# Transformer block: three attention phases and a GELU MLP, last attention gated

A Trainium2 kernel in raw Bass, and a series of changes to it. Each change is traced through the code, then its result is given.

The kernel runs 16 row tiles through attention phases A and B, a tanh-form GELU MLP, and a third attention phase D whose output is scaled by a tanh gate; each phase adds to a residual stream kept in DRAM. Every engine has its own hand-ordered program, and counting semaphores are the only order between engines. In an attention step for item g, PE computes scores for g, transposes the probabilities of g - 1 and multiplies item g - 2 by its values, while it also projects halves of the next pair into PSUM banks `U_BANK` and `U_BANK + 1`. ACT and DVE evacuate those halves, DVE masks and takes maxima, ACT exponentiates, and SP spreads the transposed row sums through DRAM. Projection weights and inputs are split into high and low parts so that the reduced-precision matmul keeps fp32 accuracy.

## The inputs

The reference program's inputs, by name, type and shape:

~~~text
x: float32 [16, 128, 512]
ctx_2048: float32 [16, 128, 512]
mask_1x1xSxS2_fc1: float32 [1, 1, 128, 128]
mask_Bx1xSxS2_ff1: float32 [16, 1, 128, 128]
mask_BxS2_bf1: bool [16, 128]
L0_xattn_ln1_s: float32 [512]
L0_xattn_ln1_b: float32 [512]
L0_xattn_w_qkv: float32 [512, 1536]
L0_xattn_b_qkv: float32 [1536]
L0_xattn_w_ao: float32 [512, 512]
L0_xattn_b_ao: float32 [512]
L0_xattn_ln2_s: float32 [512]
L0_xattn_ln2_b: float32 [512]
L0_xattn_w_q: float32 [512, 512]
L0_xattn_b_q: float32 [512]
L0_xattn_w_kv: float32 [512, 1024]
L0_xattn_b_kv: float32 [1024]
L0_xattn_w_co: float32 [512, 512]
L0_xattn_b_co: float32 [512]
L0_xattn_ln3_s: float32 [512]
L0_xattn_ln3_b: float32 [512]
L0_xattn_w1: float32 [512, 2048]
L0_xattn_b1: float32 [2048]
L0_xattn_w2: float32 [2048, 512]
L0_xattn_b2: float32 [512]
L1_xattn_Wq: float32 [512, 512]
L1_xattn_Wk: float32 [512, 512]
L1_xattn_Wv: float32 [512, 512]
L1_xattn_Wo: float32 [512, 512]
L1_xattn_ln_gamma: float32 [512]
L1_xattn_ln_beta: float32 [512]
L1_xattn_gate: float32 [1]
~~~

## The kernel

This version passes the check below. Parts that the changes do not touch are left out, as marked.

~~~python
from collections import namedtuple
from contextlib import ExitStack
import concourse.bass as bass
from concourse import mybir
NB, T, H = 16, 128, 512
NH, HD = 16, 32
KC = H // 128
GB = 2
GT = GB * T
NG = NB // GB
FF = 4 * H
NPAIR = FF // 256
SLOTS = 8
STG = 4
EPS = 1e-5
SCALE = float(HD) ** -0.5
GELU_A, GELU_C = 0.044715, 0.7978845608028654
A, B, D = 0, 1, 2
UNITS = (dict(q=0, k=1, v=2, o=3), dict(q=4, k=5, v=6, o=7), dict(k=16, v=17, q=18, o=19))
W1_UNIT = [8, 10, 12, 14]
W2_UNIT = [9, 11, 13, 15]
COL = dict(ln1_s=0, ln1_b=4, ln2_s=8, ln2_b=12, ln3_s=16, ln3_b=20, lna_s=24, lna_b=28,
           A_q=32, A_k=36, B_q=40, B_k=44, b1=48)
NCOL = 48 + FF // 128
LN_NAME = ("ln1", "ln2", "ln3", "lna")
ROW = dict(A_v=0, A_o=1, B_v=2, B_o=3, C_o=4)
ROW_SLOT = dict(A_v=0, A_o=1, B_v=0, B_o=1, C_o=0)
HALVES = ([("q", 0), ("q", 1), ("k", 0), ("k", 1), ("v", 0), ("v", 1)],
# ... lines 29 to 34 left out
def mlp_fill(q):
    return ln_fill(2, q, (q + 1) % 2)
# ... lines 37 to 72 left out
STEPS = [attention_steps(p) for p in (A, B, D)]
# ... lines 74 to 76 left out
FILLS = ([ln_fill(0, 0, 0), ln_fill(0, 1, 1)] + [s.fill for p in (A, B) for s in STEPS[p] if s.fill]
         + [mlp_fill(q) for q in range(1, NG)] + [ln_fill(3, 0, 1), raw_fill(D, 0, 0), ln_fill(3, 1, 1)]
         + [s.fill for s in STEPS[D] if s.fill])
BEFORE = dict(zip(FILLS[1:], FILLS))
STEP_FILLS = ({s.fill for p in (A, B, D) for s in STEPS[p] if s.fill} | {ln_fill(3, 1, 1)}) - {FILLS[2]}
CHUNKS = [(u, c) for u in (2, 0, 1, 3) for c in range(KC)]
CHUNKS += [_s.weight for _s in STEPS[A] + STEPS[B] if _s.weight]
LATE = {14: [(11, 2), (12, 3), (12, 0), (12, 1)], 15: [(12, 2), (11, 3), (13, 0), (13, 1)],
# ... lines 85 to 87 left out
HI_COUNT = {key: n + 1 for n, key in enumerate(CHUNKS)}
LO_BY_DVE = [(u, c) for u in (2, 0) for c in range(KC)] + [(1, 0), (1, 1)]
LO_BY_DVE += [(u, c) for u in (16, 17, 18) for c in range(KC)]
LO_COUNT = {key: n + 1 for n, key in enumerate(k for k in CHUNKS if k not in LO_BY_DVE)}
LO_COUNT_DVE = {key: n + 1 for n, key in enumerate(LO_BY_DVE)}
STAGED = [[] for _ in range(STG)]
STAGE_OF = {}
# ... lines 95 to 112 left out
_ORDER = [(A, 0, n) for n in (4, 5, 0, 1, 2, 3)]
# ... lines 114 to 117 left out
HALF_COUNT = {u: n + 1 for n, u in enumerate(_ORDER)}
PLACE = {u: n for p in (A, B, D) for s in STEPS[p] for n, u in enumerate(s.units) if u}
# ... lines 120 to 127 left out
LAST_SPLITS = {2: (16, 0), 3: (16, 2), 4: (17, 0), 5: (17, 2), 6: (18, 0), 7: (18, 2)}
def qk_count(phase, q, n):
    return 32 * phase + 4 * q + (n if phase == A or n < 2 else n - 2) + 1
def build(nc, x, enc, mask_a, mask_b, mask_d, weights, columns, rows, gate, ident_in, out):
    f32, f32r, u8 = mybir.dt.float32, mybir.dt.float32r, mybir.dt.uint8
    ALU, ACT, AX = mybir.AluOpType, mybir.ActivationFunctionType, mybir.AxisListType
    pe, dve, act, pool, sp = nc.tensor, nc.vector, nc.scalar, nc.gpsimd, nc.sync
    with ExitStack() as ctx:
        def sb(name, shape, dt=f32):
            return ctx.enter_context(nc.sbuf_tensor(name, shape, dt))
        def sem(name):
            return ctx.enter_context(nc.semaphore(name))
# ... lines 140 to 168 left out
        ps = ctx.enter_context(nc.psum_tensor("psum", [128, 8, 512], f32))
        S_BANK, F_BANK, T_BANK, U_BANK = 0, 2, 4, 6
        spread = nc.dram_tensor("row_sums_spread", (4, KC * T), f32, kind="Internal").ap()
        xs = [x] + [nc.dram_tensor(f"stream{n}", (NB * T, H), f32, kind="Internal").ap() for n in (1, 2, 3)] + [out]
# ... lines 173 to 208 left out
        s_sq = sem("hidden_squared")
        s_th = sem("tanh")
        s_wlod = sem("w_lo_by_dve")
        s_stat = sem("ln_statistics")
# ... lines 213 to 225 left out
        s_clo = sem("ctx_lo")
        s_v = sem("v_out")
        s_x = sem("stream_updated")
        s_in = sem("tanh_argument")
        s_gy = sem("gelu_twice")
        s_ghi = sem("gelu_hi")
        s_glo = sem("gelu_lo")
        s_power = sem("minus_half_set")
        s_rstd0 = sem("ln_rstd_of_first_tile")
# ... lines 235 to 238 left out
        s_resb = sem("residual_plus_bias")
        heads = lambda v: v.rearrange("p (h n) -> p h n", n=T)
        hidden_x, hidden_w = (v[:, :, :, :].rearrange("p g c n -> p (g c n)") for v in (qT, kT))
        hx = lambda n: hidden_x[:, 512 * (n % 4):512 * (n % 4) + 512]
        hw = lambda n: hidden_w[:, 512 * (n % 4):512 * (n % 4) + 512]
        slot_of = lambda unit: unit % SLOTS
        def item(st):
            return 16 * st.phase + st.b
        def row_sum_bank(g):
            return U_BANK if sums_late(g) else U_BANK + 1
        def sums_late(g):
            return g in (0, 28, 32, 44)
        def out_bank(g):
            return U_BANK if g == 47 else U_BANK + 1
        def fill_bank(fill):
            return F_BANK if fill in STEP_FILLS else T_BANK
        def source(fill):
            if fill.ln is None:
                return enc if fill.phase == B else xs[3]
            return (x, xs[1], xs[2], enc)[fill.ln]
        def bias_row(name):
            return rows[ROW[name]:ROW[name] + 1, :].to_broadcast([128, H])
        def sp_program():
            def load_tiles(fill):
# ... lines 263 to 285 left out
            def store_residual(slot, count, stream, row):
                sp.wait_ge(s_x, count)
                sp.dma_start(xs[stream][bass.ds(row * T, T), :], res[:, slot, :]).then_inc(s_store[slot], 16)
            def load_mask(phase, b):
# ... lines 290 to 293 left out
                else:
                    if b >= 2:
                        sp.wait_ge(s_mb, 16 + b - 1)
                    sp.dma_start(mrow[:, p, :], mask_d[:, bass.ds(b * T, T)].to_broadcast([128, T])).then_inc(s_mask[p], 16)
            def store_row_sums(g):
                sp.wait_ge(s_rc, g + 1)
                if g:
                    sp.wait_ge(s_rsp, 64 * g)
                sp.dma_start(spread.rearrange("j (c n) -> (j c) n", c=KC), rsumT[:, :]).then_inc(s_rst, 16)
            def spread_row_sums(g):
                sp.wait_ge(s_rst, 16 * (g + 1))
                if g:
                    sp.wait_ge(s_clo, 2 * g)
                for j in range(4):
                    sp.dma_start(ctxn[32 * j:32 * j + 32, :], spread[j:j + 1, :].to_broadcast([32, KC * T])).then_inc(s_rsp, 16)
            def load_stream(g):
                load_residual(g % 2, g // 2 + (8 if g >= 32 else 0), g // 16 + (g >= 32), g % 16)
            def store_stream(g):
                store_residual(g % 2, g + 1 + (16 if g >= 32 else 0), g // 16 + 1 + (g >= 32), g % 16)
            def step(st):
                g = item(st)
                if st.ends and g not in (2, 34):
                    store_stream(g - 3)
                if st.ends:
                    load_stream(g - 2)
                if st.weight:
                    load_chunk(st.weight)
                if st.phase != A and st.b < NB - 1:
                    load_mask(st.phase, st.b + 1)
                if st.phase == B and st.b >= 14:
                    load_chunk(LATE[st.b][3])
                if st.prev:
                    store_row_sums(g - 1)
                    spread_row_sums(g - 1)
                if st.ahead and g > 0:
                    load_tiles(st.ahead)
                if st.phase == B and st.b >= 13:
                    for chunk in LATE[st.b + 1][:3]:
                        load_chunk(chunk)
# ... lines 333 to 348 left out
            load_tiles(FILLS[2])
            for st in STEPS[A]:
                step(st)
                if st.b == 13:
                    sp.wait_ge(s_v, 16)
                    sp.dma_start(brow[:, ROW_SLOT["B_v"], :], bias_row("B_v")).then_inc(s_row, 16)
            load_mask(B, 0)
            for st in STEPS[B]:
                step(st)
                if st.b == 1:
                    sp.wait_ge(s_resb, 16)
                    sp.dma_start(brow[:, ROW_SLOT["B_o"], :], bias_row("B_o")).then_inc(s_row, 16)
            load_tiles(mlp_fill(1))
            load_stream(30)
            load_chunk(LATE[NB][3])
            store_stream(29)
            store_row_sums(31)
            spread_row_sums(31)
            load_stream(31)
            store_stream(30)
            store_stream(31)
            sp.wait_ge(s_v, 32)
            sp.dma_start(brow[:, ROW_SLOT["C_o"], :], bias_row("C_o")).then_inc(s_row, 16)
            for c in (2, 3):
                load_chunk((13, c))
            for g in range(NG):
                for jp in range(5 if g == 0 else 0, NPAIR):
                    if jp == 0:
                        for t in range(GB):
# ... lines 378 to 390 left out
                load_residual(t, 16 + NG - 1, 2, GB * (NG - 1) + t)
            for c in range(KC):
                load_chunk((19, c))
            for t in range(GB):
                store_residual(t, 32 + 2 * (NG - 1) + t + 1, 3, GB * (NG - 1) + t)
            load_mask(D, 0)
            load_tiles(STEPS[D][0].fill)
            for st in STEPS[D]:
                step(st)
            load_stream(46)
            store_stream(45)
            load_stream(47)
            store_stream(46)
            store_stream(47)
            for p in range(2):
                sp.wait_ge(s_store[p], 16 * 32)
        def pe_program():
            def half_out(phase, q, n):
                name, half = HALVES[phase][n]
                if name != "v":
                    pe.wait_ge(s_qk, qk_count(phase, q, n))
                elif phase == D:
                    pe.wait_ge(s_va, 2 * q + half + 1)
                else:
                    pe.wait_ge(s_v, 16 * phase + 2 * q + half + 1)
            def project(phase, q, n, bank, parts=(0, 1)):
                name, half = HALVES[phase][n]
                unit = UNITS[phase][name]
# ... lines 419 to 454 left out
            def scores(g, before):
                phase, q, half, gp = g // 16, (g % 16) // 2, g % 2, (g // 2) % 2
                pe.wait_ge(s_qk, 32 * phase + 4 * q + 4)
                if g % 16 or phase == B:
                    pe.wait_ge(s_masked, 2 * g)
                if before:
                    fill_out(before)
                if g == 32:
                    pe.wait_ge(s_x, 48)
                tk = slice(T * half, T * half + T)
                for c in range(KC):
                    for j in range(4):
                        r = slice(32 * j, 32 * j + 32)
                        mm = pe.matmul(ps[:, S_BANK + j, T * c:T * c + T], qT[r, gp, c, tk], kT[r, gp, c, tk],
                                       start=True, stop=True)
                mm.then_inc(s_scores, 1)
            def fill_out(fill):
                if fill.ln is None:
                    pe.wait_ge(s_rlo, 2 * fill.n + 2)
                else:
                    pe.wait_ge(s_y, fill.n + 1)
            def transpose_prob(g, c, before):
                bank = T_BANK + c % 2
                if g == 47:
                    pe.wait_ge(s_scaled, c + 1)
                else:
                    pe.wait_ge(s_exp, 4 * g + c + 1)
                if c >= 2:
                    if c % 2 == 0:
                        pe.wait_ge(s_pta, 2 * g + 1)
                    else:
                        pe.wait_ge(s_ptd, 2 * g + 1)
                elif before:
                    fill_out(before)
                else:
                    pe.wait_ge(s_cx, 2 * (g - 1) + c + 1)
                for j in range(4):
                    s = T * (4 * c + j)
                    mm = pe.transpose(ps[:, bank, T * j:T * j + T], prob[:, g % 2, s:s + T], ident[:, :])
                mm.then_inc(s_tr, 1)
            def stream_out(g):
                pe.wait_ge(s_x, g + 1 if g < 32 else g + 17)
            def row_sums(g):
                pe.wait_ge(s_rt, g + 1)
                if sums_late(g):
                    half_out(*STEPS[g // 16][g % 16 + 1].units[0])
                elif g in (1, 33):
                    half_out(g // 16, 1, 4)
                else:
                    stream_out(g - 2)
                pe.transpose(ps[0:NH, row_sum_bank(g), 0:T], rtotal[:, g % 2, :], ident[:, :]).then_inc(s_r, 1)
            def row_sums_out(g):
                pe.wait_ge(s_rc, g + 1)
            def times_v(g):
                phase, q, gp, half = g // 16, (g % 16) // 2, (g // 2) % 2, g % 2
                pe.wait_ge(s_pta, 2 * g + 2)
                pe.wait_ge(s_ptd, 2 * g + 2)
                if phase == D:
                    pe.wait_ge(s_va, 2 * q + half + 1)
                else:
                    pe.wait_ge(s_v, 16 * phase + 2 * q + half + 1)
                for c in range(KC):
                    for j in range(4):
                        h = 4 * c + j
                        mm = pe.matmul(ps[32 * j:32 * j + 32, T_BANK + c // 2, T * c:T * c + T], vv[:, gp, half, h * HD:h * HD + HD],
                                       prob[:, g % 2, T * h:T * h + T], start=True, stop=True)
                    mm.then_inc(s_pv, 1)
            def fill_transpose(fill, before):
                if fill == ln_fill(3, 1, 1):
                    pe.wait_ge(s_x, 32 + 2 * (NG - 1))
                elif fill in STEP_FILLS:
                    pe.wait_ge(s_masked, 2 * before + 2)
                elif isinstance(before, Fill):
                    fill_out(before)
                elif before is not None:
                    pe.wait_ge(s_cx, 2 * before + 2)
                for t in range(GB):
# ... lines 532 to 569 left out
            def w2(p):
# ... lines 571 to 576 left out
                for t in range(GB):
                    acc = 2 * (1 - g % 2) + t
                    if j == 0:
                        if g == 0:
                            pe.wait_ge(s_masked, 64)
                        elif g > 1:
                            pe.wait_ge(s_x, 32 + 2 * (g - 2) + t + 1)
                    n = 0
                    for e in range(2):
# ... lines 586 to 591 left out
            def w1_bank_free(p):
# ... lines 593 to 596 left out
                elif p == 5:
                    pe.wait_ge(s_x, 32)
                else:
                    pe.wait_ge(s_hx, p - 1)
            def step(i, st):
                phase, b = st.phase, st.b
                g = item(st)
                steps = STEPS[phase]
                was = steps[i - 1] if i else (STEPS[A][-1] if phase == B else None)
                late = sums_late(g - 1)
                if st.ends:
                    times_v(g - 2)
                if g == 32:
                    scores(g, ln_fill(3, 1, 1))
                else:
                    scores(g, was.fill if was and was.fill in STEP_FILLS else None)
                if was and (was.units[2] or was.units[0]):
                    half_out(*(was.units[2] or was.units[0]))
                project(*st.units[0], U_BANK)
                if late:
                    if st.ends:
                        stream_out(g - 3)
                    project(*st.units[1], U_BANK + 1)
                if g == 0:
                    fill_transpose(st.fill, FILLS[1])
                if st.prev:
                    row_sums(g - 1)
                    transpose_prob(g - 1, 0, {1: FILLS[2], 33: raw_fill(D, 0, 0)}.get(g))
                    transpose_prob(g - 1, 1, {1: FILLS[2], 33: raw_fill(D, 0, 0)}.get(g))
                if st.fill and g:
                    fill_transpose(st.fill, g)
                if not late:
                    if st.prev:
                        row_sums_out(g - 1)
                    project(*st.units[1], U_BANK + 1)
                if st.prev:
                    transpose_prob(g - 1, 2, None)
                    transpose_prob(g - 1, 3, None)
                if st.units[2]:
                    half_out(*st.units[0])
                    if late:
                        row_sums_out(g - 1)
                    project(*st.units[2], U_BANK)
                if st.ends:
                    half_out(*st.units[1])
                    project_out(g - 2)
            def last_steps_of_b():
                for b in (14, 15):
                    g, unit = 16 + b, (B, 7, b - 12)
                    times_v(g - 2)
                    scores(g, mlp_fill(0) if b == 14 else None)
                    if b == 14:
                        row_sums_out(28)
                    w1_bank_free(2 * b - 28)
                    w1(2 * b - 28)
                    row_sums(g - 1)
                    transpose_prob(g - 1, 0, None)
                    transpose_prob(g - 1, 1, None)
                    row_sums_out(g - 1)
                    project(*unit, U_BANK + 1)
                    transpose_prob(g - 1, 2, None)
                    transpose_prob(g - 1, 3, None)
# ... lines 659 to 666 left out
                transpose_prob(31, 1, None)
                row_sums_out(31)
                project_out(30)
                transpose_prob(31, 2, None)
                transpose_prob(31, 3, None)
                w1_bank_free(4)
                w1(4)
                times_v(31)
                w2(1)
                project_out(31)
            def last_steps_of_d():
                times_v(44)
                scores(46, None)
                row_sums_out(44)
                project(D, 7, 2, U_BANK)
                row_sums(45)
                transpose_prob(45, 0, None)
                transpose_prob(45, 1, None)
                transpose_prob(45, 2, None)
                transpose_prob(45, 3, None)
                half_out(D, 7, 5)
                row_sums_out(45)
                project_out(44)
                times_v(45)
                scores(47, None)
                half_out(D, 7, 2)
                project(D, 7, 3, U_BANK)
                row_sums(46)
                transpose_prob(46, 0, None)
                transpose_prob(46, 1, None)
                row_sums_out(46)
                project_out(45)
                transpose_prob(46, 2, None)
# ... lines 700 to 709 left out
            def warm_up(times):
                for k in range(times):
                    pe.transpose(ps[:, U_BANK + 1, 128 * (k % 4):128 * (k % 4) + 128], ident[:, :], ident[:, :])
            def first_values():
                def product(t, a, w, c, first, last):
                    return pe.matmul(ps[:, U_BANK + t, :], a[:, 0, c, T * t:T * t + T], w[:, 2, c, :], start=first, stop=last)
                for t in range(GB):
                    pe.wait_ge(s_fhi, t + 1)
# ... lines 718 to 787 left out
        def act_program():
            def split(chunk):
                unit, c = chunk
                slot = slot_of(unit)
                buf, n = STAGE_OF[chunk]
                act.wait_ge(s_raw[buf], 16 * n)
                if c == 0 or unit in (12, 13, 14):
                    slot_free(unit)
                act.activation(whi[:, slot, c, :], raw[:, buf, :], ACT.Copy).then_inc(s_whi, 1)
# ... lines 797 to 809 left out
            def qk_out(phase, q, n):
# ... lines 811 to 826 left out
                ins.then_inc(s_qk, 1)
            def v_out(q, n):
                half = HALVES[D][n][1]
                bank = U_BANK + unit_bank(D, q, n)
                turn = 16 + q
                act.wait_ge(s_half, half_count(D, q, n))
                act.wait_ge(s_pv, 4 * (2 * (turn - 2) + half + 1))
                act.activation(vv[:, q % 2, half, :], ps[:, bank, :], ACT.Copy).then_inc(s_va, 1)
            def half_out(phase, q, n):
                if HALVES[phase][n][0] != "v":
                    qk_out(phase, q, n)
                elif phase == D:
                    v_out(q, n)
            def prob_out(g, c):
                act.wait_ge(s_tr, 4 * g + c + 1)
                act.activation(prob[:, g % 2, 512 * c:512 * c + 512], ps[:, T_BANK, :], ACT.Copy).then_inc(s_pta, 1)
            def exps(g, quarter, part=None):
                par = g % 2
                P = prob[:, par, :]
                act.wait_ge(s_max, 2 * g + quarter // 2 + 1)
                if quarter == 0 and g >= 2:
                    act.wait_ge(s_rt, g - 1)
                for s in range(4 * quarter + (2 if part == 1 else 0), 4 * quarter + (2 if part == 0 else 4)):
                    ins = act.activation(P[:, T * s:T * s + T], P[:, T * s:T * s + T], ACT.Exp,
                                         bias=negmax[:, par, s:s + 1], accum_out=total[:, par, s:s + 1])
                if part != 0:
                    ins.then_inc(s_exp, 1)
            def row_sums_out(g):
                act.wait_ge(s_r, g + 1)
                if g:
                    act.wait_ge(s_rst, 16 * g)
                act.activation(rsumT[:, :], ps[0:NH, row_sum_bank(g), 0:T], ACT.Copy).then_inc(s_rc, 1)
            def context_hi(g, h):
                half = slice(256 * h, 256 * h + 256)
                if g == 47:
                    act.wait_ge(s_pv, 4 * g + 2 * h + 2)
                else:
                    act.wait_ge(s_cx, 2 * g + h + 1)
                if g == 32:
                    act.wait_ge(s_w2, NG * NPAIR)
                elif g:
                    act.wait_ge(s_o, g)
                act.activation(chi[:, 0, half], ps[:, T_BANK + h, half] if g == 47 else ctxn[:, half], ACT.Copy).then_inc(s_chi, 1)
# ... lines 870 to 892 left out
            def fill_out(fill):
                if fill.ln is None:
                    fill_hi(fill)
                else:
                    fill_scale(fill)
            def tanh(p):
                act.wait_ge(s_in, p + 1)
                act.activation(hw(p), hw(p), ACT.Tanh, scale=GELU_A * GELU_C).then_inc(s_th, 1)
            def hidden_out(p):
                jp, bank = p % NPAIR, U_BANK + hidden_bank(p)
                act.wait_ge(s_h, p + 1)
                if p == 0:
# ... lines 905 to 914 left out
                act.wait_ge(s_hx, p + 1)
                if p >= 4:
                    act.wait_ge(s_glo, p - 3)
                act.activation(hw(p), hx(p), ACT.Square).then_inc(s_sq, 1)
            def step(st):
                g = item(st)
                if st.ends:
                    context_hi(g - 2, 0)
                    context_hi(g - 2, 1)
                late = sums_late(g - 1)
                if st.prev and not late:
                    row_sums_out(g - 1)
                half_out(*st.units[0])
                if late and not st.ends:
                    half_out(*st.units[1])
                if late:
                    row_sums_out(g - 1)
                if st.prev:
                    prob_out(g - 1, 0)
                if st.fill:
                    fill_out(st.fill)
                if not st.prev or not st.units[2]:
                    half_out(*st.units[1])
                exps(g, 0)
                if not st.prev:
                    half_out(*st.units[2])
                if st.ends and st.units[2]:
                    half_out(*st.units[1])
                if st.prev:
                    prob_out(g - 1, 2)
                exps(g, 1)
                if st.prev and st.units[2]:
                    half_out(*st.units[2])
                exps(g, 2)
                exps(g, 3)
                if g == 1:
                    split(STEPS[A][0].weight)
                if st.weight and g:
                    split(st.weight)
            def last_steps_of_b():
                for b in (14, 15):
# ... lines 956 to 958 left out
                    for chunk in LATE[b][:3]:
                        split(chunk)
                    row_sums_out(g - 1)
                    prob_out(g - 1, 0)
                    hidden_out(2 * b - 28)
# ... lines 964 to 969 left out
                    split(LATE[b][3])
                    tanh(b - 14)
                context_hi(30, 0)
                context_hi(30, 1)
                for chunk in LATE[NB][:2]:
                    split(chunk)
                row_sums_out(31)
                prob_out(31, 0)
                tanh(2)
                split(LATE[NB][2])
                prob_out(31, 2)
# ... lines 981 to 984 left out
            def last_steps_of_d():
                context_hi(44, 0)
                context_hi(44, 1)
                row_sums_out(45)
                prob_out(45, 0)
                exps(46, 0)
                prob_out(45, 2)
                exps(46, 1)
                half_out(D, 7, 2)
                exps(46, 2)
                exps(46, 3)
                context_hi(45, 0)
                context_hi(45, 1)
                row_sums_out(46)
                prob_out(46, 0)
                exps(47, 0)
                half_out(D, 7, 3)
                prob_out(46, 2)
                exps(47, 1)
                context_hi(46, 0)
                exps(47, 2)
                context_hi(46, 1)
                exps(47, 3)
                prob_out(47, 0)
                prob_out(47, 2)
                context_hi(47, 0)
                context_hi(47, 1)
# ... lines 1012 to 1034 left out
                split((3, c))
            act.wait_ge(s_const, 48)
            act.wait_ge(s_table, 1)
            act.activation(gatec[:, 1:2], gatec[:, 0:1], ACT.Tanh).then_inc(s_tanh, 1)
            for phase in (A, B):
                for st in STEPS[phase]:
                    if phase == A or st.b < 14:
                        step(st)
            last_steps_of_b()
            tanh(3)
            split((13, 2))
            split((13, 3))
            for p in range(5, NG * NPAIR):
                g, jp = divmod(p, NPAIR)
                tanh(p - 1)
                hidden_out(p)
                if jp == (5 if g == 0 else 4):
                    fill_scale(mlp_fill(g + 1) if g < NG - 1 else ln_fill(3, 0, 1))
                if (g, jp) == (0, 6):
                    for c in range(KC):
                        split((15, c))
                if g == NG - 1 and jp in LAST_SPLITS:
# ... lines 1057 to 1059 left out
            fill_hi(raw_fill(D, 0, 0))
            tanh(NG * NPAIR - 1)
            half_out(D, 0, 0)
            half_out(D, 0, 1)
# ... lines 1064 to 1066 left out
            for c in range(KC):
                split((19, c))
            for st in STEPS[D]:
                if st.b < 14:
                    step(st)
            last_steps_of_d()
        def dve_program():
            def split(chunk):
                unit, c = chunk
                slot = slot_of(unit)
                buf, n = STAGE_OF[chunk]
                dve.wait_ge(s_whi, HI_COUNT[chunk])
                dve.tensor_tensor(wlo[:, slot, c, :], raw[:, buf, :], whi[:, slot, c, :].bitcast(f32),
                                  ALU.subtract).then_inc(s_wlod, 1)
            def statistics(fill):
                n = fill.n
                for t in range(GB):
                    dve.wait_ge(s_lnx[t], 16 * (n + 1))
                    if n:
                        dve.wait_ge(s_xhat, 2 * n)
                    dve.bn_stats(stats[:, t, :], lnx[:, t, :]).then_inc(s_stat, 1)
                dve.wait_ge(s_stat, 4 * n + 2)
                for t in range(GB):
                    dve.bn_aggr(mv[:, t, :], stats[:, t, :]).then_inc(s_stat, 1)
            def normalise(fill):
                dve.wait_ge(s_rstd, 2 * fill.n + 2)
                for t in range(GB):
                    dve.tensor_scalar(lnx[:, t, :], lnx[:, t, :], mv[:, t, 0:1], rstd[:, t:t + 1],
                                      ALU.subtract, ALU.mult).then_inc(s_xhat, 1)
# ... lines 1096 to 1137 left out
            def mask_scores(g, h):
                phase, b, par = g // 16, g % 16, g % 2
                P = prob[:, par, :]
# ... lines 1141 to 1151 left out
            def row_max(g, h):
# ... lines 1153 to 1159 left out
                dve.tensor_reduce(negmax[:, par, 8 * h:8 * h + 8], heads(prob[:, par, 1024 * h:1024 * h + 1024]),
                                  AX.X, ALU.max, negate=True).then_inc(s_max, 1)
            def inverse_sums(g):
                par = g % 2
                dve.wait_ge(s_exp, 4 * g + 4)
# ... lines 1165 to 1168 left out
            def prob_out(g, c):
                dve.wait_ge(s_tr, 4 * g + c + 1)
                dve.tensor_copy(prob[:, g % 2, 512 * c:512 * c + 512], ps[:, T_BANK + 1, :]).then_inc(s_ptd, 1)
            def context(g, h):
                half = slice(256 * h, 256 * h + 256)
                dve.wait_ge(s_pv, 4 * g + 2 * h + 2)
                dve.wait_ge(s_rsp, 64 * (g + 1))
                dve.tensor_tensor(ctxn[:, half], ps[:, T_BANK + h, half], ctxn[:, half], ALU.mult).then_inc(s_cx, 1)
            def context_lo(g, h):
                half = slice(256 * h, 256 * h + 256)
                dve.wait_ge(s_chi, 2 * g + h + 1)
                dve.tensor_tensor(clo[:, 0, half], ps[:, T_BANK + h, half] if g == 47 else ctxn[:, half],
                                  chi[:, 0, half].bitcast(f32), ALU.subtract).then_inc(s_clo, 1)
            def v_out(phase, q, n):
                name, half = HALVES[phase][n]
                if name != "v" or phase == D:
                    return
                bank = U_BANK + unit_bank(phase, q, n)
                turn = 8 * phase + q
                dve.wait_ge(s_half, half_count(phase, q, n))
                if turn >= 2:
                    dve.wait_ge(s_pv, 4 * (2 * (turn - 2) + half + 1))
                if phase == B and q == 0:
                    dve.wait_ge(s_row, 16)
                dve.tensor_tensor(vv[:, q % 2, half, :], ps[:, bank, :], brow[:, ROW_SLOT["AB"[phase] + "_v"], :],
                                  ALU.add).then_inc(s_v, 1)
            def stream(g):
                par = g % 2
                dve.wait_ge(s_o, g + 1)
                if g // 16 == D:
                    dve.wait_ge(s_res[par], 16 * (g // 2 + 1 + 8))
                    dve.scalar_tensor_tensor(res[:, par, :], ps[:, out_bank(g), :], gatec[:, 1:2], res[:, par, :],
                                             ALU.mult, ALU.add).then_inc(s_x, 1)
                else:
                    dve.wait_ge(s_resb, g + 1)
                    dve.tensor_tensor(res[:, par, :], ps[:, U_BANK + 1, :], res[:, par, :], ALU.add).then_inc(s_x, 1)
            def gelu_hi(p):
                dve.wait_ge(s_th, p + 1)
                dve.scalar_tensor_tensor(hw(p), hw(p), 1.0, hx(p), ALU.add, ALU.mult).then_inc(s_gy, 1)
                dve.wait_ge(s_gy, p + 1)
                if p == 3:
                    dve.wait_ge(s_o, 32)
                elif p in (1, 2):
                    dve.wait_ge(s_w2, p)
                elif p:
                    dve.wait_ge(s_w2, p - 1)
                dve.tensor_scalar(chi[:, gelu_buffer(p), :], hw(p), 0.5, None, ALU.mult).then_inc(s_ghi, 1)
            def gelu_lo(p):
                dve.wait_ge(s_ghi, p + 1)
                dve.scalar_tensor_tensor(clo[:, gelu_buffer(p), :], hw(p), 0.5, chi[:, gelu_buffer(p), :].bitcast(f32),
                                         ALU.mult, ALU.subtract).then_inc(s_glo, 1)
            def tanh_argument(p):
                dve.wait_ge(s_sq, p + 1)
                dve.scalar_tensor_tensor(hw(p), hw(p), 1.0 / GELU_A, hx(p), ALU.add, ALU.mult).then_inc(s_in, 1)
            def mlp_out(g):
                for t in range(GB):
                    dve.wait_ge(s_w2, NPAIR * (g + 1))
                    dve.wait_ge(s_resb, 32 + 2 * g + t + 1)
                    dve.tensor_tensor(res[:, t, :], ps[:, 2 * (1 - g % 2) + t, :], res[:, t, :], ALU.add).then_inc(s_x, 1)
            def scale_rows(g, quarter):
                par = g % 2
                hs = slice(4 * quarter, 4 * quarter + 4)
                P = heads(prob[:, par, 512 * quarter:512 * quarter + 512])
# ... lines 1232 to 1235 left out
                dve.wait_ge(s_rq, quarter + 1)
                dve.tensor_tensor(P, P, rtotal[:, par, hs].unsqueeze(2).to_broadcast([128, 4, T]), ALU.mult).then_inc(s_scaled, 1)
            def step(st):
                phase, b, g = st.phase, st.b, item(st)
                if st.ends:
                    context(g - 2, 0)
                    context(g - 2, 1)
                make_mask_bias(g)
                mask_scores(g, 0)
                if st.ends:
                    inverse_sums(g - 1)
                mask_scores(g, 1)
                if st.prev and not st.ends:
                    inverse_sums(g - 1)
                if st.ends:
                    context_lo(g - 2, 0)
                    context_lo(g - 2, 1)
                if st.prev:
                    prob_out(g - 1, 1)
                v_out(*st.units[0])
                row_max(g, 0)
                if st.fill and st.fill.ln is None:
                    fill_split(st.fill)
                row_max(g, 1)
                if st.fill and st.fill.ln is not None:
                    fill_split(st.fill)
                if st.prev:
                    prob_out(g - 1, 3)
                v_out(*st.units[1])
                if st.units[2]:
                    v_out(*st.units[2])
                if st.ahead and st.ahead.ln is not None:
                    statistics(st.ahead)
                    normalise(st.ahead)
                if st.ends:
                    stream(g - 2)
            def last_steps_of_b():
                for b in (14, 15):
                    g = 16 + b
                    context(g - 2, 0)
                    context(g - 2, 1)
                    make_mask_bias(g)
                    mask_scores(g, 0)
                    mask_scores(g, 1)
                    inverse_sums(g - 1)
                    context_lo(g - 2, 0)
                    context_lo(g - 2, 1)
                    prob_out(g - 1, 1)
                    row_max(g, 0)
                    row_max(g, 1)
                    prob_out(g - 1, 3)
                    v_out(B, 7, b - 12)
                    if b == 15:
                        gelu_hi(0)
                        gelu_lo(0)
                    tanh_argument(b - 14)
                    stream(g - 2)
                context(30, 0)
                context(30, 1)
                inverse_sums(31)
                context_lo(30, 0)
                context_lo(30, 1)
                prob_out(31, 1)
                tanh_argument(2)
                gelu_hi(1)
                gelu_lo(1)
                stream(30)
                prob_out(31, 3)
                tanh_argument(3)
                context(31, 0)
                context(31, 1)
                context_lo(31, 0)
                context_lo(31, 1)
                gelu_hi(2)
                gelu_lo(2)
                stream(31)
                gelu_hi(3)
                gelu_lo(3)
                tanh_argument(4)
            def last_steps_of_d():
                context(44, 0)
                context(44, 1)
                make_mask_bias(46)
                mask_scores(46, 0)
                row_max(46, 0)
                mask_scores(46, 1)
                row_max(46, 1)
                inverse_sums(45)
                context_lo(44, 0)
                context_lo(44, 1)
# ... lines 1326 to 1334 left out
                row_max(47, 1)
                inverse_sums(46)
                context_lo(45, 0)
                context_lo(45, 1)
# ... lines 1339 to 1391 left out
            dve.wait_ge(s_avrow, 16)
            v_out(A, 0, 4)
            v_out(A, 0, 5)
            statistics(FILLS[1])
            normalise(FILLS[1])
# ... lines 1397 to 1406 left out
            dve.wait_ge(s_tanh, 1)
            dve.wait_ge(s_wlo, LO_COUNT[1, KC - 1])
            for phase in (A, B):
                for st in STEPS[phase]:
                    if phase == A or st.b < 14:
                        step(st)
            last_steps_of_b()
            statistics(mlp_fill(1))
            normalise(mlp_fill(1))
            for p in range(5, NG * NPAIR):
                g, jp = divmod(p, NPAIR)
                gelu_hi(p - 1)
                if jp == (6 if g == 0 else 5):
                    gelu_lo(p - 1)
                    tanh_argument(p)
                else:
                    tanh_argument(p)
                    gelu_lo(p - 1)
                fill = mlp_fill(g + 1) if g < NG - 1 else ln_fill(3, 0, 1)
                if jp == 1:
# ... lines 1427 to 1433 left out
                if g == NG - 1 and jp in LAST_SPLITS:
                    unit, c = LAST_SPLITS[jp]
                    split((unit, c))
                    split((unit, c + 1))
            gelu_hi(NG * NPAIR - 1)
            gelu_lo(NG * NPAIR - 1)
            fill_split(raw_fill(D, 0, 0))
            statistics(ln_fill(3, 1, 1))
            mlp_out(NG - 1)
            normalise(ln_fill(3, 1, 1))
            fill_split(ln_fill(3, 1, 1))
            for st in STEPS[D]:
                if st.b < 14:
                    step(st)
            last_steps_of_d()
        def pool_program():
            def split(chunk):
                unit, c = chunk
                slot = slot_of(unit)
                buf, n = STAGE_OF[chunk]
                pool.wait_ge(s_whi, HI_COUNT[chunk])
                pool.tensor_tensor(wlo[:, slot, c, :], raw[:, buf, :], whi[:, slot, c, :].bitcast(f32),
                                   ALU.subtract).then_inc(s_wlo, 1)
# ... lines 1457 to 1487 left out
            def step(st):
                phase, b, g = st.phase, st.b, item(st)
                if phase != D:
                    add_mask_bias(g)
                if g == 0:
                    split((3, 2))
                    split((3, 3))
                if st.ends and phase != D:
                    attention_residual(g - 2)
                if st.fill and st.fill.ln is not None:
                    fill_lo(st.fill)
                if st.ahead and st.ahead.ln is not None:
                    inverse_deviation(st.ahead)
                if g == 1:
                    split(STEPS[A][0].weight)
                if st.weight and g:
                    split(st.weight)
            def last_steps_of_b():
                for b in (14, 15):
                    g = 16 + b
                    add_mask_bias(g)
                    attention_residual(g - 2)
                    for chunk in LATE[b]:
                        split(chunk)
                attention_residual(30)
                for chunk in LATE[NB]:
                    split(chunk)
                attention_residual(31)
# ... lines 1516 to 1571 left out
def kernel(x, ctx_2048, mask_1x1xSxS2_fc1, mask_Bx1xSxS2_ff1, mask_BxS2_bf1, **p):
# ... lines 1573 to 1596 left out
    args = [nc.dram_tensor(k, v.shape, mybir.dt.from_np(v.dtype), kind="ExternalInput").ap() for k, v in arrays.items()]
    args.append(nc.dram_tensor("result", (NB * T, H), mybir.dt.float32, kind="ExternalOutput").ap())
# ... lines 1599 to 1602 left out
~~~

## The check

Each version is built for the chip and then run in the instruction-level simulator with its race detector on. The run must end, and the outputs must be finite and agree with the reference within bounds. A version can fail by a data race (a PSUM bank conflict among them), a semaphore race, a deadlock, NaN or inf, wrong values, a read of memory that it has not written, or a refusal by the build. The simulator fills memory that was never written with NaN and refuses most reads of bytes that still belong to an earlier tile.

## Change 1, to the kernel above

~~~diff
--- before.py
+++ after.py
@@ -943,7 +943,7 @@
                 if st.prev:
                     prob_out(g - 1, 2)
                 exps(g, 1)
-                if st.prev and st.units[2]:
+                if st.units[2]:
                     half_out(*st.units[2])
                 exps(g, 2)
                 exps(g, 3)
@@ -1041,9 +1041,9 @@
                     if phase == A or st.b < 14:
                         step(st)
             last_steps_of_b()
-            tanh(3)
             split((13, 2))
             split((13, 3))
+            tanh(3)
             for p in range(5, NG * NPAIR):
                 g, jp = divmod(p, NPAIR)
                 tanh(p - 1)
~~~

ACT's step now evacuates st.units[2] after exps(g, 1) whenever that unit exists, and the splits of (13, 2) and (13, 3) go ahead of tanh(3). Two things are to be checked: whether every step, the ones without st.prev included, evacuates each half exactly once so that s_qk matches qk_count, and whether both splits can finish before tanh(3) has run.

ACT's `step` keeps `if not st.prev:` with `half_out(*st.units[2])` behind `exps(g, 0)`, and the later call now tests only `if st.units[2]:`. Item 0 has no predecessor and three units, halves 0, 1 and 2 of pair 1; half 2 is `("k", 0)`, so both calls run `qk_out` on it. Each writes the same part of `kT` and ends in `ins.then_inc(s_qk, 1)`. Both wait on the same projection count, and `exps(0, 1)` between them waits only on `s_max`. No semaphore puts the second write of `kT` behind completion of the first, which is a data race.

The chip is harmed as well. `qk_count(A, 1, 2)` is 7, and `s_qk` 7 lets PE reuse `U_BANK` under the second read. The surplus increment, 8 before half 3 is out, first misleads PE in step 1, after the two writes.

`split((13, 2))` needs a load that SP issues behind `store_stream(31)`, so behind `s_x` 32. DVE runs `stream(31)` ahead of `gelu_hi(3)`, its first need of `tanh(3)`, so the splits can finish.

Verdict: it fails with a data race.

Result: the version failed with a data race.

~~~text
RaceCondition: Single-core race (core 0)
WRITE(kT) without proper synchronization with prior op WRITE(kT) which is Activation instruction #47, but this WRITE is only synchronized with Activation instructions through #36.
Prior Instruction I-11296 : ACT Activation wait:S[half_unit_projected]>=9 out=[dt.float32@kT_set+1024:[[2048, 128], [1, 256]]] in=[dt.float32@psum_set+3072:[[4096, 128], [1, 256]], dt.float32@columns_set+36:[[64, 128], [1, 1]], 1, 0] func=ActivationFunctionType.Identity 
Current Instruction I-11304 : ACT Activation wait:S[half_unit_projected]>=9 out=[dt.float32@kT_set+1024:[[2048, 128], [1, 256]]] in=[dt.float32@psum_set+3072:[[4096, 128], [1, 256]], dt.float32@columns_set+36:[[64, 128], [1, 1]], 1, 0] func=ActivationFunctionType.Identity 
~~~

## Change 2, to the kernel above

~~~diff
--- before.py
+++ after.py
@@ -245,9 +245,7 @@
         def item(st):
             return 16 * st.phase + st.b
         def row_sum_bank(g):
-            return U_BANK if sums_late(g) else U_BANK + 1
-        def sums_late(g):
-            return g in (0, 28, 32, 44)
+            return U_BANK if g in (0, 32) else U_BANK + 1
         def out_bank(g):
             return U_BANK if g == 47 else U_BANK + 1
         def fill_bank(fill):
@@ -492,16 +490,14 @@
                     s = T * (4 * c + j)
                     mm = pe.transpose(ps[:, bank, T * j:T * j + T], prob[:, g % 2, s:s + T], ident[:, :])
                 mm.then_inc(s_tr, 1)
-            def stream_out(g):
-                pe.wait_ge(s_x, g + 1 if g < 32 else g + 17)
             def row_sums(g):
                 pe.wait_ge(s_rt, g + 1)
-                if sums_late(g):
-                    half_out(*STEPS[g // 16][g % 16 + 1].units[0])
+                if g in (0, 32):
+                    half_out(g // 16, 1, 3)
                 elif g in (1, 33):
                     half_out(g // 16, 1, 4)
                 else:
-                    stream_out(g - 2)
+                    pe.wait_ge(s_x, g - 1 if g < 32 else g + 15)
                 pe.transpose(ps[0:NH, row_sum_bank(g), 0:T], rtotal[:, g % 2, :], ident[:, :]).then_inc(s_r, 1)
             def row_sums_out(g):
                 pe.wait_ge(s_rc, g + 1)
@@ -603,7 +599,6 @@
                 g = item(st)
                 steps = STEPS[phase]
                 was = steps[i - 1] if i else (STEPS[A][-1] if phase == B else None)
-                late = sums_late(g - 1)
                 if st.ends:
                     times_v(g - 2)
                 if g == 32:
@@ -613,9 +608,7 @@
                 if was and (was.units[2] or was.units[0]):
                     half_out(*(was.units[2] or was.units[0]))
                 project(*st.units[0], U_BANK)
-                if late:
-                    if st.ends:
-                        stream_out(g - 3)
+                if st.prev and not st.ends:
                     project(*st.units[1], U_BANK + 1)
                 if g == 0:
                     fill_transpose(st.fill, FILLS[1])
@@ -625,8 +618,8 @@
                     transpose_prob(g - 1, 1, {1: FILLS[2], 33: raw_fill(D, 0, 0)}.get(g))
                 if st.fill and g:
                     fill_transpose(st.fill, g)
-                if not late:
-                    if st.prev:
+                if st.ends or not st.prev:
+                    if st.ends:
                         row_sums_out(g - 1)
                     project(*st.units[1], U_BANK + 1)
                 if st.prev:
@@ -634,7 +627,7 @@
                     transpose_prob(g - 1, 3, None)
                 if st.units[2]:
                     half_out(*st.units[0])
-                    if late:
+                    if st.prev and not st.ends:
                         row_sums_out(g - 1)
                     project(*st.units[2], U_BANK)
                 if st.ends:
@@ -645,8 +638,6 @@
                     g, unit = 16 + b, (B, 7, b - 12)
                     times_v(g - 2)
                     scores(g, mlp_fill(0) if b == 14 else None)
-                    if b == 14:
-                        row_sums_out(28)
                     w1_bank_free(2 * b - 28)
                     w1(2 * b - 28)
                     row_sums(g - 1)
@@ -677,11 +668,11 @@
             def last_steps_of_d():
                 times_v(44)
                 scores(46, None)
-                row_sums_out(44)
-                project(D, 7, 2, U_BANK)
                 row_sums(45)
                 transpose_prob(45, 0, None)
                 transpose_prob(45, 1, None)
+                half_out(D, 7, 4)
+                project(D, 7, 2, U_BANK)
                 transpose_prob(45, 2, None)
                 transpose_prob(45, 3, None)
                 half_out(D, 7, 5)
@@ -921,29 +912,25 @@
                 if st.ends:
                     context_hi(g - 2, 0)
                     context_hi(g - 2, 1)
-                late = sums_late(g - 1)
-                if st.prev and not late:
+                if st.ends:
                     row_sums_out(g - 1)
                 half_out(*st.units[0])
-                if late and not st.ends:
+                if st.prev and not st.ends:
                     half_out(*st.units[1])
-                if late:
                     row_sums_out(g - 1)
                 if st.prev:
                     prob_out(g - 1, 0)
                 if st.fill:
                     fill_out(st.fill)
-                if not st.prev or not st.units[2]:
+                if not st.prev:
                     half_out(*st.units[1])
                 exps(g, 0)
-                if not st.prev:
-                    half_out(*st.units[2])
-                if st.ends and st.units[2]:
+                if st.ends:
                     half_out(*st.units[1])
                 if st.prev:
                     prob_out(g - 1, 2)
                 exps(g, 1)
-                if st.prev and st.units[2]:
+                if st.units[2]:
                     half_out(*st.units[2])
                 exps(g, 2)
                 exps(g, 3)
@@ -1041,9 +1028,9 @@
                     if phase == A or st.b < 14:
                         step(st)
             last_steps_of_b()
-            tanh(3)
             split((13, 2))
             split((13, 3))
+            tanh(3)
             for p in range(5, NG * NPAIR):
                 g, jp = divmod(p, NPAIR)
                 tanh(p - 1)
@@ -1262,11 +1249,11 @@
                 if st.prev:
                     prob_out(g - 1, 3)
                 v_out(*st.units[1])
-                if st.units[2]:
-                    v_out(*st.units[2])
                 if st.ahead and st.ahead.ln is not None:
                     statistics(st.ahead)
                     normalise(st.ahead)
+                if st.units[2]:
+                    v_out(*st.units[2])
                 if st.ends:
                     stream(g - 2)
             def last_steps_of_b():
~~~

Row sums of items 28 and 44 move to U_BANK + 1, sums_late goes, and PE, ACT and DVE steps are reordered to match. Two things are to be checked: whether w1(0) and project(D, 7, 2, U_BANK) write U_BANK only after its last half is evacuated, and whether ACT's order of half_out and row_sums_out fits PE's waits in every step.

`row_sum_bank` now names `U_BANK` for items 0 and 32 only. Halves 2 and 3 of pair 7 are projected in the last steps, so before them `U_BANK` last held a q or k half of pair 7. `scores(30)` waits for `s_qk` 32 + 28 + 4 = 64 and `scores(46)` for 96; `qk_count` gives half 4 63 and 95, half 5 64 and 96. `w1(0)` and `project(D, 7, 2, U_BANK)` stand behind those waits, so both write an evacuated bank. In `U_BANK + 1`, `row_sums(28)` waits for `stream(26)` (27) and `row_sums(44)` for `stream(42)` (59).

With `st.ends`, PE's `row_sums` needs no half of its step, so ACT may run `row_sums_out` first; PE then projects `st.units[1]`, evacuated after `exps(g, 0)` where ACT takes it. In steps 1 and 33 PE projects two units and `row_sums` awaits half 3, the first; ACT evacuates its own of the two before `row_sums_out`, and DVE takes half 4 of phase A. Steps 0 and 32 evacuate three units, once each.

The splits of (13, 2) and (13, 3) need `s_x` 32, and `stream(31)` precedes DVE's need of `tanh(3)`.

Verdict: it passes the check.

Result: the version passed the check.

## Change 3, to the kernel above

~~~diff
--- before.py
+++ after.py
@@ -501,7 +501,7 @@
                 elif g in (1, 33):
                     half_out(g // 16, 1, 4)
                 else:
-                    stream_out(g - 2)
+                    pe.wait_ge(s_x, g - 1 if g < 32 else g + 15)
                 pe.transpose(ps[0:NH, row_sum_bank(g), 0:T], rtotal[:, g % 2, :], ident[:, :]).then_inc(s_r, 1)
             def row_sums_out(g):
                 pe.wait_ge(s_rc, g + 1)
@@ -645,8 +645,6 @@
                     g, unit = 16 + b, (B, 7, b - 12)
                     times_v(g - 2)
                     scores(g, mlp_fill(0) if b == 14 else None)
-                    if b == 14:
-                        row_sums_out(28)
                     w1_bank_free(2 * b - 28)
                     w1(2 * b - 28)
                     row_sums(g - 1)
~~~

The call stream_out(g - 2) in row_sums becomes an explicit wait on s_x, and PE no longer calls row_sums_out(28) before w1(0). Two things are to be checked: whether the new expression gives the same s_x target for every g that reaches that branch, and whether another PE wait orders ACT's read of row sums 28 in U_BANK before w1(0) writes there.

`stream_out(n)` waits for n + 1 below 32 and n + 17 from there. With n = g - 2 the target is g - 1 for g up to 33 and g + 15 from 34. The new expression changes over at 32, so the two differ for items 32 and 33 alone. Item 32 is taken by `sums_late`, item 33 by `elif g in (1, 33)`. Every item that reaches the branch gets the same target.

PE transposes row sums 28 into `U_BANK` in step 29. ACT's step 29 calls `row_sums_out(28)`, then `prob_out(28, 0)`, then `prob_out(28, 2)`; each item adds two to `s_pta`, so these bring it to 57 and 58. At b = 14 PE first runs `times_v(28)`, whose wait is `s_pta` at 2 * 28 + 2 = 58, and `w1(0)` comes behind it.

The Trainium skill's page "PSUM — Partial Sum Buffer" states that the ScalarE queue is strict FIFO, with attached increments fired on completion. The 58th increment therefore stands behind the read of `U_BANK`, and `w1(0)` writes after it.

Verdict: it passes the check.

Result: the version passed the check.

## Change 4, on top of change 2

~~~diff
--- before.py
+++ after.py
@@ -912,13 +912,11 @@
                 if st.ends:
                     context_hi(g - 2, 0)
                     context_hi(g - 2, 1)
-                if st.ends:
-                    row_sums_out(g - 1)
                 half_out(*st.units[0])
                 if st.prev and not st.ends:
                     half_out(*st.units[1])
+                if st.prev:
                     row_sums_out(g - 1)
-                if st.prev:
                     prob_out(g - 1, 0)
                 if st.fill:
                     fill_out(st.fill)
@@ -1229,10 +1227,8 @@
                     context(g - 2, 1)
                 make_mask_bias(g)
                 mask_scores(g, 0)
-                if st.ends:
-                    inverse_sums(g - 1)
                 mask_scores(g, 1)
-                if st.prev and not st.ends:
+                if st.prev:
                     inverse_sums(g - 1)
                 if st.ends:
                     context_lo(g - 2, 0)
@@ -1295,10 +1291,8 @@
                 context_lo(31, 1)
                 gelu_hi(2)
                 gelu_lo(2)
+                tanh_argument(4)
                 stream(31)
-                gelu_hi(3)
-                gelu_lo(3)
-                tanh_argument(4)
             def last_steps_of_d():
                 context(44, 0)
                 context(44, 1)
@@ -1400,6 +1394,8 @@
             last_steps_of_b()
             statistics(mlp_fill(1))
             normalise(mlp_fill(1))
+            gelu_hi(3)
+            gelu_lo(3)
             for p in range(5, NG * NPAIR):
                 g, jp = divmod(p, NPAIR)
                 gelu_hi(p - 1)
~~~

ACT evacuates st.units[0] before row_sums_out(g - 1), DVE runs inverse_sums(g - 1) after both mask_scores, and gelu_hi(3), gelu_lo(3) and tanh_argument(4) change places. Two things are to be checked: whether PE can supply scores and st.units[0] to the reordered steps without first needing s_rt or s_rc, and whether nothing before the new place of gelu_hi(3) waits for s_glo to count it.

PE's `step` issues `times_v(g - 2)`, `scores`, a `half_out` of the previous step and `project(*st.units[0], U_BANK)` ahead of `row_sums(g - 1)`, its first wait on `s_rt`; the wait on `s_rc` stands further back. `scores` needs `s_qk` and `s_masked` 2g, both from earlier steps. DVE can thus finish both `mask_scores` and reach `inverse_sums(g - 1)`, which waits for `s_exp` 4g from ACT's previous step. ACT can evacuate its unit and then wait on `s_r`. DVE's `prob_out(g - 1, 1)`, fed by transposes behind `row_sums(g - 1)`, follows `inverse_sums(g - 1)`. No circle closes.

`gelu_lo(3)` is the fourth count of `s_glo`, and `hidden_out(p)` waits for p - 3, so `hidden_out(7)` is the first ACT call to need it, inside the loop. Ahead of `gelu_hi(3)`, `tanh_argument(4)` needs `s_sq` 5, whose Square needs `s_glo` 1. `stream(31)` needs `s_o` 32, and PE's `project_out(31)` follows `w2(1)`. `statistics` and `normalise` wait on `s_lnx`, `s_xhat`, `s_stat` and `s_rstd`. The fourth count is not awaited there.

Verdict: it passes the check.

Result: the version passed the check.

## Change 5, on top of change 3

~~~diff
--- before.py
+++ after.py
@@ -501,7 +501,7 @@
                 elif g in (1, 33):
                     half_out(g // 16, 1, 4)
                 else:
-                    pe.wait_ge(s_x, g - 1 if g < 32 else g + 15)
+                    stream_out(g - 2)
                 pe.transpose(ps[0:NH, row_sum_bank(g), 0:T], rtotal[:, g % 2, :], ident[:, :]).then_inc(s_r, 1)
             def row_sums_out(g):
                 pe.wait_ge(s_rc, g + 1)
@@ -634,7 +634,7 @@
                     transpose_prob(g - 1, 3, None)
                 if st.units[2]:
                     half_out(*st.units[0])
-                    if late:
+                    if st.prev and not st.ends:
                         row_sums_out(g - 1)
                     project(*st.units[2], U_BANK)
                 if st.ends:
@@ -919,29 +919,23 @@
                 if st.ends:
                     context_hi(g - 2, 0)
                     context_hi(g - 2, 1)
-                late = sums_late(g - 1)
-                if st.prev and not late:
+                half_out(*st.units[0])
+                if st.prev and not st.ends:
+                    half_out(*st.units[1])
+                if st.prev:
                     row_sums_out(g - 1)
-                half_out(*st.units[0])
-                if late and not st.ends:
-                    half_out(*st.units[1])
-                if late:
-                    row_sums_out(g - 1)
-                if st.prev:
                     prob_out(g - 1, 0)
                 if st.fill:
                     fill_out(st.fill)
-                if not st.prev or not st.units[2]:
+                if not st.prev:
                     half_out(*st.units[1])
                 exps(g, 0)
-                if not st.prev:
-                    half_out(*st.units[2])
-                if st.ends and st.units[2]:
+                if st.ends:
                     half_out(*st.units[1])
                 if st.prev:
                     prob_out(g - 1, 2)
                 exps(g, 1)
-                if st.prev and st.units[2]:
+                if st.units[2]:
                     half_out(*st.units[2])
                 exps(g, 2)
                 exps(g, 3)
@@ -1039,9 +1033,9 @@
                     if phase == A or st.b < 14:
                         step(st)
             last_steps_of_b()
-            tanh(3)
             split((13, 2))
             split((13, 3))
+            tanh(3)
             for p in range(5, NG * NPAIR):
                 g, jp = divmod(p, NPAIR)
                 tanh(p - 1)
~~~

The s_x wait becomes stream_out(g - 2) again, ACT's step drops its sums_late cases, PE's row_sums_out before st.units[2] now tests st.prev and st.ends, and tanh(3) follows two splits. Two things are to be checked: whether items 28 and 44, still in U_BANK, are read before PE overwrites that bank, and whether ACT's single order satisfies PE's waits in late and other steps.

ACT's step 29 runs `row_sums_out(28)` before `prob_out(28, 0)` and `prob_out(28, 2)`, which bring `s_pta` to 57 and 58. `times_v(28)` waits for 58 ahead of `w1(0)`, and ACT's queue is FIFO, so the row sums are read first. For item 44, `row_sums_out(44)` waits for `s_rc` 45 right before `project(D, 7, 2, U_BANK)`. Steps 29 and 45 have no third unit: halves 2 and 3 of pair 7 go to the last steps, and the four left fill the two unconditional projections of two steps. Steps 1 and 33, with `st.prev` and not `st.ends`, keep their `row_sums_out`.

In late steps `row_sums` awaits `st.units[0]`, which ACT now evacuates before `row_sums_out`. In the others it awaits `s_rt` and `s_x`, or in steps 2 and 34 `s_rt` and half 4 of the step before; PE then projects `st.units[1]`, and ACT, where it is not half 4 of phase A, takes it after `exps(g, 0)`, before the `prob_out(g - 1, 2)` whose transposes follow it on PE. Every unit has one call per step.

The two splits need `s_x` 32, and `stream(31)` precedes `gelu_hi(3)`, DVE's first need of `tanh(3)`.

Verdict: it passes the check.

Result: the version passed the check.

## Change 6, on top of change 4

~~~diff
--- before.py
+++ after.py
@@ -357,13 +357,13 @@
                     sp.wait_ge(s_resb, 16)
                     sp.dma_start(brow[:, ROW_SLOT["B_o"], :], bias_row("B_o")).then_inc(s_row, 16)
             load_tiles(mlp_fill(1))
+            store_stream(29)
             load_stream(30)
             load_chunk(LATE[NB][3])
-            store_stream(29)
             store_row_sums(31)
             spread_row_sums(31)
+            store_stream(30)
             load_stream(31)
-            store_stream(30)
             store_stream(31)
             sp.wait_ge(s_v, 32)
             sp.dma_start(brow[:, ROW_SLOT["C_o"], :], bias_row("C_o")).then_inc(s_row, 16)
@@ -395,11 +395,13 @@
             load_tiles(STEPS[D][0].fill)
             for st in STEPS[D]:
                 step(st)
-            load_stream(46)
-            store_stream(45)
-            load_stream(47)
-            store_stream(46)
-            store_stream(47)
+            for g in (45, 46, 47):
+                store_stream(g)
+                if g < 47:
+                    load_stream(g + 1)
+                if g == 45:
+                    store_row_sums(46)
+                    spread_row_sums(46)
             for p in range(2):
                 sp.wait_ge(s_store[p], 16 * 32)
         def pe_program():
~~~

SP's tails of B and D store each stream before loading the next, and D's tail issues store_row_sums(46) and spread_row_sums(46) after store_stream(45). Two things are to be checked: whether no stream that SP waits for on s_x needs a transfer SP issues later, and whether every access of spread and ctxn is ordered by the s_rst, s_rsp and s_clo counts.

`store_stream(29)` waits for `s_x` 30; `stream(29)` uses the residual loaded in step 31 and row sums spread in step 30. `store_stream(30)` needs `load_stream(30)`, issued just before, and row sums 30 from step 31. `store_stream(45)` needs `load_stream(45)` from step 47 and row sums 45 from step 46. None of these streams needs a later transfer.

SP runs `step(st)` for all of `STEPS[D]`, and step 47 already calls `store_row_sums(46)` and `spread_row_sums(46)`. The tail calls both again. The four reads of `spread` in the first call raise `s_rsp` from 64 * 46 = 2944 to 3008. The repeated store writes `spread` after waiting on `s_rsp` only for 2944, the count that item 45 completed. The `s_x` 62 before it counts `stream(45)`, which needed no more than that. The Trainium skill's page "DMA: Bandwidth & Descriptors" says that nothing orders DMAs across the 16 engines over which a queue's DMAs are spread, so the write races with those reads.

The repeated spread is a second fault: `s_clo` 92 does not protect item 46's product in `ctxn`. It follows the store in SP's program.

Verdict: it fails with a data race.

Result: the version failed with a data race.

~~~text
RaceCondition: Single-core race (core 0)
WRITE(row_sums_spread) without proper synchronization with prior op READ(row_sums_spread) that updates row_sums_spread to 2960, but this WRITE only waited on row_sums_spread >= 2944. Both are SDMA packets (numbered per (queue, engine) ring, over the whole run, in the order their producers registered them): prior is packets on HWDGE queue of SP (qSPDynamicHW) engines 0,1,2,3,4,5,6,7,8,9,10,11,12,13,14,15 (#565 on engine 0); current is packets on HWDGE queue of SP (qSPDynamicHW) engines 0,1,2,3,4,5,6,7,8,9,10,11,12,13,14,15 (#571 on engine 0): the two DMAs spray these bytes over their engines di [cut]
[cut]
~~~

## Change 7, on top of change 2

~~~diff
--- before.py
+++ after.py
@@ -1295,10 +1295,8 @@
                 context_lo(31, 1)
                 gelu_hi(2)
                 gelu_lo(2)
+                tanh_argument(4)
                 stream(31)
-                gelu_hi(3)
-                gelu_lo(3)
-                tanh_argument(4)
             def last_steps_of_d():
                 context(44, 0)
                 context(44, 1)
@@ -1400,6 +1398,8 @@
             last_steps_of_b()
             statistics(mlp_fill(1))
             normalise(mlp_fill(1))
+            gelu_hi(3)
+            gelu_lo(3)
             for p in range(5, NG * NPAIR):
                 g, jp = divmod(p, NPAIR)
                 gelu_hi(p - 1)
~~~

DVE runs tanh_argument(4) before stream(31), and gelu_hi(3) with gelu_lo(3) after normalise(mlp_fill(1)). Two things are to be checked: whether s_sq can reach 5, with hw(4) free for its new contents, before stream(31) has run, and whether statistics and normalise of mlp_fill(1) can complete without any engine first needing s_ghi or s_glo from gelu_hi(3) and gelu_lo(3).

`hw(4)` is `hidden_w` slot 4 % 4 = 0, last used by p = 0. The Square that fills it, in `hidden_out(4)`, waits for `s_glo` at 4 - 3 = 1, and `gelu_lo(0)`, its last reader, runs at b = 15. ACT goes from `last_steps_of_b()` through two splits and `tanh(3)` into a loop from p = 5, so `hidden_out(4)` lies inside `last_steps_of_b`. PE's `w1(4)` stands ahead of `project_out(31)`, which `stream(31)` needs for `s_o` 32. So `s_sq` reaches 5 without `stream(31)`.

`statistics` waits on `s_lnx`, `s_xhat` and `s_stat`, `normalise` on `s_rstd`. The tiles of `mlp_fill(1)` come from `xs[2]`, and SP issues their load before `load_stream(30)`. The first `hidden_out` to need `s_glo` 4 is p = 7, in the loop, and the one `w2` call shown on PE before `project_out(31)` is `w2(1)`.

`gelu_hi(3)` needs `s_th` 4. ACT's splits before `tanh(3)` need loads behind `s_x` 32, and `stream(31)` still precedes `gelu_hi(3)`. It also stays ahead of `gelu_hi(4)`, so the counts keep their order.

Verdict: it passes the check.

Result: the version passed the check.
